# A change to a kernel

A Trainium2 kernel in raw Bass. Each change is traced through the code before it is run; then its result is given, and at the end why.

## The inputs

From the reference program:

~~~python
kernel_name = 'mk_adaln_d1_jaxref_r8_b07b06'
~~~

The reference program's inputs, by name, type and shape:

~~~text
L0_attn_x: float32 [4, 1024, 128]
L0_attn_A_log: float32 [128, 16]
L0_attn_B_param: float32 [128, 16]
L0_attn_C_param: float32 [128, 16]
L0_attn_log_dt: float32 [128]
L0_attn_in_w: float32 [256, 128]
L0_attn_in_b: float32 [256]
L0_attn_out_w: float32 [128, 128]
L0_attn_out_b: float32 [128]
L0_attn_ln_g: float32 [128]
L0_attn_ln_b: float32 [128]
L0_ffn_W_proj: float32 [128, 128]
L0_ffn_b_proj: float32 [128]
L0_ffn_W_gate: float32 [128, 8]
L0_ffn_W1: float32 [8, 128, 512]
L0_ffn_b1: float32 [8, 512]
L0_ffn_ln1_g: float32 [8, 512]
L0_ffn_ln1_b: float32 [8, 512]
L0_ffn_W2: float32 [8, 512, 128]
L0_ffn_b2: float32 [8, 128]
L0_ffn_ln_g: float32 [128]
L0_ffn_ln_b: float32 [128]
L0_c: float32 [4, 128]
L0_wmod: float32 [128, 768]
~~~

## The kernel

This version passes the check below. Parts that the changes do not touch are left out, as marked.

~~~python
import concourse.bass as bass
from concourse import mybir
from contextlib import ExitStack
FP32 = mybir.dt.float32
BF16 = mybir.dt.bfloat16
I32 = mybir.dt.int32
ALU = mybir.AluOpType
ACT = mybir.ActivationFunctionType
AX = mybir.AxisListType
P = 128
B, L, D = 4, 1024, 128
NS = 16
IC = L // P
NT = B * IC
HT = IC // 2
N = B * L
E, H = 8, 512
KC = H // P
CAPACITY = int(2.0 * N / E)
MAX_TILES = N // P + E - 1
QD = 32
JQ = P // QD
LN_EPS = 1e-5
LOG_LO = -18.420680743952367
PJ = D + E
RING = 3
AHEAD = 5
TRING = 6
class Steps:
    def __init__(self, eng, sem):
        self.eng, self.sem, self.base, self.n = eng, sem, 0, 0
    def mark(self, ins):
        ins.then_inc(self.sem, 1)
        self.n += 1
        return self.now()
    def now(self):
        return self.base + self.n
    def settle(self, upto=None):
        self.eng.wait_ge(self.sem, self.now() if upto is None else upto)
    def enter(self, i, per):
        self.start, self.per = self.base + self.n, per
        self.base, self.n = self.start + i * per, 0
    def leave(self, rounds):
        assert self.n == self.per, (self.n, self.per)
        self.base, self.n = self.start + rounds * self.per, 0
def adaln_program(nc, x, A_log, B_param, C_param, log_dt, in_w, in_b, out_w, out_b, ln_g, ln_b,
                  W_proj, b_proj, W_gate, W1, b1, ln1_g, ln1_b, W2, b2, f_ln_g, f_ln_b, c, wmod, out):
    k_pad = nc.dram_tensor("k_pad", [D, 2 * P], FP32, kind="Internal").ap()
    la_rows = nc.dram_tensor("la_rows", [D, NS], FP32, kind="Internal").ap()
    xf_rows = nc.dram_tensor("xf_rows", [N, D], FP32, kind="Internal").ap()
    y_rows = nc.dram_tensor("y_rows", [N, D], FP32, kind="Internal").ap()
    ctx = ExitStack()
    with ctx:
        def sb(name, shape, dt=FP32):
            return ctx.enter_context(nc.sbuf_tensor(name, shape, dt))
        def sem(name):
            return ctx.enter_context(nc.semaphore(name))
        X = sb("X", [P, B, IC, D])
        Hh = sb("Hh", [P, B, IC, D])
        U = sb("U", [P, IC, B, D])
        Z = sb("Z", [P, IC, B, D])
        BIG = sb("BIG", [P, TRING * 4 * JQ * P])
        T = BIG[:, :].rearrange("p (s g j r) -> p s g j r", s=TRING, g=4, j=JQ)
        W1s = BIG[:, 0:E * H].rearrange("p (e h) -> p e h", e=E)
        W2s = BIG[:, E * H:2 * E * H].rearrange("p (e k d) -> p e k d", e=E, k=KC)
        SBk = sb("SBk", [P, QD, JQ, IC * B])
        V = sb("V", [P, QD, P])
        Wst = sb("Wst", [P, (D + 1) * NS])
        XF = U[:, :, :, :].rearrange("p a b d -> p (a b) d")
        KN = SBk[:, 0:NS].rearrange("p g j m -> p g (j m)")
        NR = sb("NR", [P, IC, D])
        NTt = sb("NTt", [P, IC, P])
        YT2 = V[:, 0:IC, :]
        YS = sb("YS", [P, 2, 4, P])
        St = sb("St", [P, IC, QD, B])
        Stmp = sb("Stmp", [P, QD, B])
        MOD = sb("MOD", [P, B, 4, D])
        GT = YS[:, 0]
        GT2 = YS[:, 1]
        GL = sb("GL", [P, B, D])
        GLB = sb("GLB", [P, B, D])
# ... lines 82 to 86 left out
        AL = sb("AL", [P, NS])
        BP = sb("BP", [P, NS])
        CP = sb("CP", [P, NS])
        LD = sb("LD", [P, 1])
        EA = sb("EA", [P, NS])
        DT = sb("DT", [P, 1])
        LA32 = sb("LA32", [P, QD])
        CB32 = sb("CB32", [P, QD])
        LAT = sb("LAT", [P, QD])
        CBT = sb("CBT", [P, QD])
        AQ = sb("AQ", [P, QD])
        KP = sb("KP", [P, 2 * P])
# ... lines 99 to 117 left out
        WPG = sb("WPG", [P, PJ])
        WPB = sb("WPB", [P, B, PJ])
        row_in = sb("row_in", [3, 2 * D])
        row_out = sb("row_out", [3, D])
        row_pj = sb("row_pj", [3, PJ])
        row_pb = sb("row_pb", [3, B * PJ])
        part_in = sb("part_in", [3, 2 * D], BF16)
        part_out = sb("part_out", [3, D], BF16)
        part_pb = sb("part_pb", [3, B * PJ], BF16)
# ... lines 127 to 135 left out
        BR = BIG[0:3, 2 * E * H:2 * E * H + (E * H + E * D) // 2].bitcast(BF16)
# ... lines 137 to 146 left out
        LG = flat_w[:, 0:NT * E].rearrange("p (t e) -> p t e", e=E)
# ... lines 148 to 172 left out
        OR = flat_s[:, 0:NT * P // 2].bitcast(BF16).rearrange("p (t r) -> p t r", t=NT)
        OT = flat_s[:, NT * P // 2:NT * P // 2 + NT * 3 * MAX_TILES // 2].bitcast(BF16).rearrange(
# ... lines 175 to 185 left out
        NH = flat_v[:, 0:RING * H].rearrange("p (u h) -> p u h", u=RING)
        AT = flat_v[:, RING * H:2 * RING * H].rearrange("p (u k q) -> p u k q", u=RING, k=KC)
        XG = flat_v[:, 2 * RING * H:2 * RING * H + RING * D].rearrange("p (u d) -> p u d", u=RING)
        XT = flat_v[:, 2 * RING * H + RING * D:2 * RING * (H + D)].rearrange("p (u d) -> p u d", u=RING)
        FO = flat_w[:, NT * E:NT * E + RING * D].rearrange("p (u d) -> p u d", u=RING)
# ... lines 191 to 194 left out
        PS = ctx.enter_context(nc.psum_tensor("PS", [P, 8, 512], FP32))
# ... lines 196 to 218 left out
        s_aq = sem("chunk_decay_ready")
# ... lines 220 to 228 left out
        s_wge = sem("router_weight_copied")
        s_r2 = sem("projection_bias_products")
        s_r2e = sem("projection_weights_ready")
        s_gl = sem("final_gates_ready")
        s_b3 = sem("bias_parts_ready")
# ... lines 234 to 237 left out
        s_vh = sem("modulated_variances_ready")
        s_rh = sem("modulated_rstds_ready")
        s_nb = sem("norm_shifts_ready")
        s_var1 = sem("hidden_variance_ready")
        s_rsd1 = sem("hidden_rstd_ready")
        s_n = sem("norm_rows_ready")
        s_tp = sem("rows_transposed")
        s_nt = sem("transposes_copied")
        s_uz = sem("in_products")
        s_uze = sem("in_products_used")
        s_sin = sem("chunk_inputs")
        s_st = sem("chunk_states_ready")
        s_sbd = sem("block_states_ready")
        s_in = sem("conv_inside_done")
        s_y = sem("conv_bank_done")
        s_ys = sem("conv_bank_copied")
        s_yt = sem("conv_bank_transposed")
        s_yz = sem("gated_bank_ready")
        s_tp2 = sem("gated_rows_transposed")
        s_nt2 = sem("gated_transposes_copied")
        s_op = sem("out_products")
        s_tp3 = sem("norm2_rows_transposed")
        s_nt3 = sem("norm2_transposes_copied")
        s_pj = sem("projections")
        s_pje = sem("projections_copied")
        s_xf = sem("projected_rows_in_dram")
        s_w12 = sem("expert_weights_loaded")
        s_yzr = sem("expert_rows_zeroed")
        s_m = sem("assignment_ready")
        s_cnt = sem("counts_ready")
# ... lines 268 to 273 left out
        s_g = [sem(f"rows_gathered{u}") for u in range(RING)]
        s_xp = sem("gathered_transposed")
        s_xt = sem("gathered_transpose_copied")
        s_h = sem("hidden_ready")
        s_nh = sem("hidden_normed")
        s_hp = sem("hidden_transposed")
        s_a = sem("gelu_ready")
        s_o = sem("expert_out")
        s_f = sem("expert_rows_ready")
        s_sc = [sem(f"rows_scattered{u}") for u in range(RING)]
        s_x1 = sem("x1_ready")
        s_x1b = sem("x1_shifted")
        s_yl = [sem(f"expert_rows_loaded{b}") for b in range(B)]
        s_res = sem("result_ready")
        s_out = sem("result_stored")
        s_dve = sem("dve_steps")
        s_pool = sem("pool_steps")
        def pb_product(b):
            return PS[0:3, 0, 0:PJ] if b == B - 1 else PS[0:3, 1, 64 + b * PJ:64 + b * PJ + PJ]
        def bc(ap, shape):
            return ap.to_broadcast(shape)
        block = ctx.enter_context(nc.Block())
        @block.sync
        def _(sp):
            with nc.allow_non_contiguous_dma("small vectors"):
                for dst, src in ((AL[:], A_log), (LD[:], log_dt.rearrange("(d a) -> d a", a=1)),
                                 (BP[:], B_param), (CP[:], C_param)):
                    sp.dma_start(dst, src).then_inc(s_ssm, 16)
                for b in range(B):
                    sp.dma_start(X[:, b], x[b].rearrange("(i p) d -> p i d", p=P)).then_inc(s_x if b else s_x0, 16)
                for dst, src in ((outw, out_w), (wpr[:], W_proj), (wgt[:], W_gate),
                                 (bpc[:], b_proj.rearrange("(d a) -> d a", a=1)),
                                 (lngc[:], ln_g.rearrange("(d a) -> d a", a=1)),
                                 (lnbc[:], ln_b.rearrange("(d a) -> d a", a=1)),
                                 (row_in[:], bass.AP(tensor=in_b.tensor, offset=0, ap=[[0, 3], [1, 2 * D]])),
                                 (row_out[:], bass.AP(tensor=out_b.tensor, offset=0, ap=[[0, 3], [1, D]])),
                                 (row_pj[:, 0:D], bass.AP(tensor=b_proj.tensor, offset=0, ap=[[0, 3], [1, D]]))):
                    sp.dma_start(dst, src).then_inc(s_w, 16)
            sp.wait_ge(s_la, 1)
            sp.dma_start(la_rows, LA32[:, 0:NS]).then_inc(s_ld, 16)
            sp.wait_ge(s_ld, 16)
            sp.dma_start(Wst[:, 0:D * NS],
                         bass.AP(tensor=la_rows.tensor, offset=0, ap=[[0, P], [1, D * NS]])).then_inc(s_lb, 16)
            sp.wait_ge(s_kp, 1)
            sp.dma_start(k_pad, KP[:]).then_inc(s_kd, 16)
            for dst, src in ((gb1[:, 0, :], ln1_g.rearrange("e (k p) -> (e k) p", p=P)),
                             (gb1[:, 1, :], ln1_b.rearrange("e (k p) -> (e k) p", p=P)),
                             (b1n[:], b1.rearrange("e (k p) -> (e k) p", p=P)), (b2n[:], b2)):
                sp.dma_start(dst, src).then_inc(s_e, 16)
            for m, src in enumerate((f_ln_g, f_ln_b)):
                sp.dma_start(lngb[:, m, :], bass.AP(tensor=src.tensor, offset=0, ap=[[0, P], [1, D]])
                             ).then_inc(s_bc, 16)
            def toeplitz(k):
                for j in range(JQ):
                    src = bass.AP(tensor=k_pad.tensor, offset=(QD * j + 4 * k) * 2 * P,
                                  ap=[[1, P], [2 * P, 4], [1, P]])
                    sp.dma_start(T[:, k % TRING, :, j, :], src).then_inc(s_t[k], 16)
            sp.wait_ge(s_kd, 16)
            for k in range(TRING):
                toeplitz(k)
            sp.wait_ge(s_sbz, 2 * B)
            sp.dma_start(y_rows.rearrange("(p t) d -> p (t d)", p=P),
                         SBk[:].rearrange("p g j m -> p (g j m)")).then_inc(s_yzr, 16)
            for k in range(TRING, 8):
                sp.wait_ge(s_in, k - TRING + 1)
                toeplitz(k)
            sp.wait_ge(s_y, 8)
            sp.dma_start(W1s, W1.rearrange("e d h -> d e h")).then_inc(s_w12, 16)
            sp.dma_start(W2s, W2.rearrange("e (k q) d -> q e k d", q=P)).then_inc(s_w12, 16)
            sp.wait_ge(s_b3, 2)
            for q in range(3):
                sp.dma_start(BR1[q:q + 1].rearrange("p e h -> p (e h)"), b1p[:, q, :]).then_inc(s_br, 16)
                sp.dma_start(BR2[q:q + 1].rearrange("p e d -> p (e d)"), b2p[:, q, :]).then_inc(s_br, 16)
            for b in range(B):
                sp.wait_ge(s_pje, 2 * b + 2)
                sp.dma_start(xf_rows[b * L:(b + 1) * L].rearrange("(i p) d -> p i d", p=P),
                             XF[:, b * IC:(b + 1) * IC, :]).then_inc(s_xf, 16)
            for u in range(RING):
                sp.wait_ge(s_sc[u], 16 * (MAX_TILES // RING))
            for b in range(B):
                sp.dma_start(U[:, b * 2:(b + 1) * 2].rearrange("p a b d -> p (a b) d"),
                             y_rows[b * L:(b + 1) * L].rearrange("(i p) d -> p i d", p=P)).then_inc(s_yl[b], 16)
            for b in range(B):
                sp.wait_ge(s_res, b + 1)
                sp.dma_start(out[b].rearrange("(i p) d -> p i d", p=P), Hh[:, b]).then_inc(s_out, 16)
            sp.wait_ge(s_out, 16 * B)
        @block.gpsimd
        def _(pool):
            g = nc.gpsimd
            step = Steps(pool, s_pool)
            def count_up(dst, n, base, per, channel):
                return g.iota(dst, pattern=[[per, n]], base=base, channel_multiplier=channel,
                              allow_small_or_imprecise_dtypes=True)
            step.mark(g.memset(ident[:], 0.0))
            step.mark(g.memset(onesb[:], 1.0))
            count_up(iota_d[:], P, P - 1, -1, 0)
            count_up(iota_d1[:], P, P, -1, 0)
            count_up(part[:], 1, 0, 0, 1)
# ... lines 372 to 377 left out
            g.memset(ones3[:], 1.0).then_inc(s_one, 1)
            pool.wait_ge(s_iota, 1)
            pool.wait_ge(s_one, 1)
            pool.wait_ge(s_la, 2)
            def v_exponents(c):
                n = QD // 4
                g.tensor_tensor(V[:, c * n:c * n + n, :], bc(iota_d1[:].unsqueeze(1), [P, n, P]),
                                bc(LAT[:, c * n:c * n + n].unsqueeze(2), [P, n, P]), ALU.mult).then_inc(s_vl, 1)
            def rstd(w, h, ready, done, count):
                pool.wait_ge(ready, count)
                g.tensor_tensor(rs[:, w, h, :], ve[:, w, h, :], half[:, 0:HT], ALU.pow).then_inc(done, 1)
            def zero_states(q):
                n = QD // (2 * B)
                g.memset(SBk[:, n * q:n * q + n].rearrange("p g j m -> p (g j m)"), 0.0).then_inc(s_sbz, 1)
            v_exponents(0)
            v_exponents(1)
# ... lines 394 to 396 left out
            v_exponents(3)
            pool.wait_ge(s_kp, 1)
            zero_states(0)
            def norm_step(q, h, clear):
                if clear:
                    pool.wait_ge(s_n, q - 2)
                rstd(1, 1 - h, s_vh, s_rh, q)
                rstd(0, 1 - h, s_vx, s_rx, q + 2)
                zero_states(q)
            for q in range(1, 2 * B - 1):
                norm_step(q, q % 2, q > 2)
            pool.wait_ge(s_n, 5)
            rstd(1, 0, s_vh, s_rh, 2 * B - 1)
            zero_states(2 * B - 1)
            pool.wait_ge(s_n, 6)
            rstd(1, 1, s_vh, s_rh, 2 * B)
            count_up(iota_b[:], P, 0, 1, 0)
# ... lines 414 to 422 left out
            g.affine_select(out=lower[:], in_=onesb[:], pattern=[[1, P]], compare_op=ALU.is_gt, fill=0.0,
                            base=0, channel_multiplier=-1).then_inc(s_one, 1)
            pool.wait_ge(s_gl, 1)
            for q in range(2 * B):
                pool.wait_ge(s_n, 2 * B + q - 1)
                rstd(1, q % 2, s_vh, s_rh, 2 * B + q + 1)
                b, t = q // 2, HT * (q % 2)
                g.tensor_tensor(Hh[:, b, t:t + HT], X[:, b, t:t + HT], bc(GLB[:, b:b + 1, :], [P, HT, D]),
                                ALU.add).then_inc(s_x1b, 1)
            pool.wait_ge(s_idx, 1)
            pool.wait_ge(s_xf, 16 * B)
            pool.wait_ge(s_yzr, 16)
            def gather(t):
                u = t % RING
                if t >= RING:
                    pool.wait_ge(s_xp, t - RING + 1)
                pool.indirect_dma_start(out=XG[:, u, :], out_offset=None, in_=xf_rows,
                                        in_offset=bass.IndirectOffsetOnAxis(ap=idgi[:, t:t + 1], axis=0),
                                        bounds_check=N - 1, oob_is_err=False).then_inc(s_g[u], 16)
            def scatter(t):
                pool.wait_ge(s_f, t + 1)
                pool.indirect_dma_start(out=y_rows, out_offset=bass.IndirectOffsetOnAxis(ap=idsi[:, t:t + 1], axis=0),
                                        in_=FO[:, t % RING, :], in_offset=None,
                                        bounds_check=N - 1, oob_is_err=False).then_inc(s_sc[t % RING], 16)
            for t in range(AHEAD):
                gather(t)
            for t in range(MAX_TILES + RING + 1):
                if t < MAX_TILES + RING:
                    pool.wait_ge(s_var1, t + 1)
                    g.tensor_tensor(rs1[:, t % RING, :], ve1[:, t % RING, :], half[:, 0:2],
                                    ALU.pow).then_inc(s_rsd1, 1)
                if t + AHEAD < MAX_TILES:
                    gather(t + AHEAD)
                if t > RING:
                    scatter(t - RING - 1)
        @block.scalar
        def _(act):
            a = nc.scalar
            with nc.allow_non_contiguous_dma("c transposed"):
                act.dma_start(cT[:], c.rearrange("b d -> d b")).then_inc(s_c, 16)
            act.dma_start(wm, wmod.rearrange("k (m d) -> k m d", m=6)).then_inc(s_wm, 16)
            act.dma_start(inw, in_w.rearrange("(a p) d -> p a d", p=P)).then_inc(s_w0, 16)
            act.wait_ge(s_ssm, 64)
            a.activation(EA[:], AL[:], ACT.Exp)
            a.activation(DT[:], LD[:], ACT.Exp).then_inc(s_ea, 1)
            act.wait_ge(s_c, 16)
            a.activation(scT[:], cT[:], ACT.Silu).then_inc(s_silu, 1)
            act.wait_ge(s_kl, 1)
            a.activation(KN, KN, ACT.Exp).then_inc(s_ke, 1)
            act.wait_ge(s_ptr, 1)
            a.copy(inwT[:], PS[:, 0, 0:2 * D])
            a.copy(outwT[:], PS[:, 0, 2 * D:3 * D])
            a.copy(wprT, PS[:, 0, 3 * D:4 * D]).then_inc(s_etr, 1)
            for b in range(B):
                act.wait_ge(s_mod, b + 1)
# ... lines 478 to 480 left out
            act.wait_ge(s_mod, B + 1)
            a.copy(MOD[:, :, 3, :], PS[:, 6, :].rearrange("p (b d) -> p b d", b=B)).then_inc(s_me, 1)
            a.activation(AQ[:], LAT[:], ACT.Exp, scale=float(P)).then_inc(s_aq, 1)
            act.wait_ge(s_lb, 16)
            a.activation(Wst[:, 0:D * NS], Wst[:, 0:D * NS], ACT.Exp,
# ... lines 486 to 488 left out
            def tiles(buf, b, h):
                return buf[:, bass.ds(b, 1), HT * h:HT * h + HT, :].rearrange("p a i d -> p (a i) d")
            def normed(src, b, h, before, turned, clear):
                q = 2 * b + h
                act.wait_ge(s_nb, before + q + 1)
                if clear:
                    act.wait_ge(turned, q - 1)
                for i in range(HT):
                    last = a.activation(NR[:, HT * h + i, :], tiles(src, b, h)[:, i, :], ACT.Identity,
                                        bias=nb[:, h, i:i + 1], scale=rs[:, 1, h, i:i + 1])
                last.then_inc(s_n, 1)
            def turned(b, h):
                act.wait_ge(s_tp, 2 * b + h + 1)
                a.copy(NTt[:, HT * h:HT * h + HT, :], PS[:, h, :]).then_inc(s_nt, 1)
            def split_uz(b, h):
                act.wait_ge(s_uz, 2 * b + h + 1)
                src = PS[:, 2 + 2 * h:4 + 2 * h, :].rearrange("p k (a c) -> p (k a) c", a=2)
                a.copy(U[:, HT * h:HT * h + HT, bass.ds(b, 1), :].rearrange("p i a d -> p (i a) d"), src[:, :, 0:D])
                a.activation(Z[:, HT * h:HT * h + HT, bass.ds(b, 1), :].rearrange("p i a d -> p (i a) d"),
                             src[:, :, D:2 * D], ACT.Silu).then_inc(s_uze, 1)
            act.wait_ge(s_r1, 1)
            normed(Hh, 0, 0, 0, s_tp, False)
            turned(0, 0)
            normed(Hh, 0, 1, 0, s_tp, False)
            split_uz(0, 0)
            turned(0, 1)
            with nc.scalar.Fori(1, B) as b:
                normed(Hh, b, 0, 0, s_tp, True)
                split_uz(b - 1, 1)
                turned(b, 0)
                normed(Hh, b, 1, 0, s_tp, True)
                split_uz(b, 0)
                turned(b, 1)
            split_uz(B - 1, 1)
            act.wait_ge(s_ptr, 2)
            a.copy(gb1T[:].rearrange("p m e k -> p (m e k)"), PS[:, 1, 0:2 * QD]).then_inc(s_etr, 1)
            act.wait_ge(s_st, 1)
            act.wait_ge(s_yzr, 16)
            for j in (2, 3):
                a.copy(SBk[QD * j:QD * j + QD, :, j, :].rearrange("p g (i b) -> p i g b", b=B),
                       St[QD * j:QD * j + QD]).then_inc(s_sbd, 1)
            for k in range(8):
                act.wait_ge(s_y, k + 1)
                if k >= 2:
                    act.wait_ge(s_yt, k - 1)
                dst = YS[:, k % 2, :, P - 1:P]
                dst = bass.AP(tensor=dst.tensor, offset=dst.offset, ap=[*dst.ap[:-1], [-1, P]])
                a.copy(dst, PS[:, k, :].rearrange("p (g q) -> p g q", g=4)).then_inc(s_ys, 1)
            def gated(q):
                h = q % 2
                act.wait_ge(s_tp2, q + 1)
                if q >= 2:
                    act.wait_ge(s_op, q - 1)
                a.copy(YT2[:, HT * h:HT * h + HT, :], PS[:, h, :]).then_inc(s_nt2, 1)
            def projected(q):
                act.wait_ge(s_pj, q + 1)
                src = PS[:, 6:8, :].rearrange("p k (a c) -> p (k a) c", a=2)
                a.copy(XF[:, HT * q:HT * q + HT, :], src[:, :, 0:D])
                a.copy(LG[:, HT * q:HT * q + HT, :], src[:, :, D:PJ]).then_inc(s_pje, 1)
            def turned2(q):
                h = q % 2
                act.wait_ge(s_tp3, q + 1)
                a.copy(NTt[:, HT * h:HT * h + HT, :], PS[:, 4 + h, :]).then_inc(s_nt3, 1)
            gated(0)
            for q in range(2 * B + 3):
# ... lines 554 to 563 left out
            def copy_xt(t, u, first):
                act.wait_ge(s_xp, t + 1)
                if not first:
                    act.wait_ge(s_h, t - RING + 1)
                a.copy(XT[:, u, :], PS[:, 4, 0:P]).then_inc(s_xt, 1)
            def gelu(t, u, first):
                e = act.value_load(texpi[0:1, bass.ds(t, 1)], min_val=0, max_val=E - 1)
                act.wait_ge(s_hp, t + 1)
                if not first:
                    act.wait_ge(s_o, t - RING + 1)
                for k in range(KC):
                    a.activation(AT[:, u, k, :], PS[:, 3, P * k:P * k + P], ACT.Gelu,
                                 bias=gb1T[:, 1, bass.ds(e, 1), k],
                                 scale=gb1T[:, 0, bass.ds(e, 1), k]).then_inc(s_a, 1)
# ... lines 578 to 590 left out
        def _(dve):
# ... lines 592 to 612 left out
            def tiles(buf, b, h):
                return buf[:, bass.ds(b, 1), HT * h:HT * h + HT, :].rearrange("p a i d -> p (a i) d")
            def row_stats(src, w, h):
                c = 4 * w + 2 * h
                v.memset(tick[:, c:c + 1], 0.0)
                for i in range(HT):
                    last = v.bn_stats(st[:, w, h, i, :], src[:, i, :])
                return last
            def row_means(w, h):
                c = 4 * w + 2 * h + 1
                v.memset(tick[:, c:c + 1], 0.0)
                for i in range(HT):
                    last = v.bn_aggr(mv[:, w, h, i, :], st[:, w, h, i, :])
                return last
            def row_vars(w, h):
                return v.tensor_scalar(ve[:, w, h, :], mv[:, w, h, :, 1], LN_EPS, None, ALU.add)
            def shifts(h):
                return v.scalar_tensor_tensor(nb[:, h, :], mv[:, 1, h, :, 0], -1.0, rs[:, 1, h, :],
                                              ALU.mult, ALU.mult)
            def modulate(b, h, first=False, last=False):
# ... lines 633 to 664 left out
                step.mark(row_stats(dst, 1, h))
            def three_parts(row, part_row, tmp):
                for m in range(2):
                    step.mark(v.tensor_copy(tmp, row))
                    step.settle()
                    step.mark(v.scalar_tensor_tensor(row, tmp, below[:, m:m + 1], row, ALU.mult, ALU.add))
                    step.settle()
                return v.tensor_copy(part_row, row)
# ... lines 673 to 682 left out
            step.settle()
            v.tensor_reduce(KP[:, 0:P], KN.rearrange("p n l -> p l n"), AX.X, ALU.add).then_inc(s_kp, 1)
            modulate(0, 0, first=True)
            dve.wait_ge(s_w, 144)
# ... lines 687 to 690 left out
            step.settle()
            three_parts(row_in[:], part_in[:], part_in[:]).then_inc(s_r1e, 1)
            dve.wait_ge(s_x, 16 * (B - 1))
            dve.wait_ge(s_me, B)
# ... lines 695 to 703 left out
            row_vars(1, 1).then_inc(s_vh, 1)
            dve.wait_ge(s_rh, 2 * B)
            shifts(1).then_inc(s_nb, 1)
            step.mark(v.tensor_copy(cbsT[:, 0, :], PS[:, 7, 256:260]))
            step.mark(v.tensor_scalar(cbsT[:, 1, :], PS[:, 7, 260:264], 1.0, None, ALU.add))
            step.mark(v.tensor_copy(WPG[:, 0:D], wpr[:]))
            step.mark(v.tensor_copy(WPG[:, D:PJ], PS[:, 7, 264:272]))
            step.mark(v.tensor_copy(row_pj[:, D:PJ], PS[0:3, 7, 272:280]))
            step.settle()
            for b in range(B):
                last = v.tensor_scalar(WPB[:, b, :], WPG[:], cbsT[:, 1, b:b + 1], None, ALU.mult)
            last.then_inc(s_wge, 1)
            dve.wait_ge(s_r2, 1)
            for b in range(B):
                last = v.tensor_tensor(row_pb[:, b * PJ:b * PJ + PJ], row_pj[:],
                                       pb_product(b), ALU.add)
            step.mark(last)
            step.settle()
            step.mark(three_parts(row_out[:], part_out[:], part_out[:]))
            three_parts(row_pb[:], part_pb[:], part_pb[:]).then_inc(s_r2e, 1)
            dve.wait_ge(s_me, B + 1)
            for m in (2, 3):
                step.mark(v.scalar_tensor_tensor(GT, MOD[:, :, m, :], -1.0, MOD[:, :, m, :], ALU.mult, ALU.max))
                step.mark(v.tensor_scalar(GT2, MOD[:, :, m, :], 0.0, 2.0, ALU.is_ge, ALU.mult))
                step.settle()
                step.mark(v.tensor_scalar(GT2, GT2, -1.0, None, ALU.add))
                step.mark(v.tensor_scalar(GT, GT, 0.25, None, ALU.max))
                step.settle()
                step.mark(v.tensor_tensor(MOD[:, :, m, :], GT, GT2, ALU.mult))
                step.settle()
            dve.wait_ge(s_bc, 32)
            v.tensor_tensor(GL[:], MOD[:, :, 3, :], bc(lngb[:, 0:1, :], [P, B, D]), ALU.mult)
            v.tensor_tensor(GLB[:], MOD[:, :, 3, :], bc(lngb[:, 1:2, :], [P, B, D]), ALU.mult).then_inc(s_gl, 1)
            dve.wait_ge(s_e, 64)
            for nat, rest, parts in ((b1n, b1r, b1p), (b2n, b2r, b2p)):
                step.mark(v.tensor_copy(parts[:, 0, :], nat[:]))
                step.settle()
                step.mark(v.tensor_tensor(rest[:], nat[:], parts[:, 0, :], ALU.subtract))
                step.settle()
                step.mark(v.tensor_copy(parts[:, 1, :], rest[:]))
                step.settle()
                step.mark(v.tensor_tensor(rest[:], rest[:], parts[:, 1, :], ALU.subtract))
                step.settle()
                v.tensor_copy(parts[:, 2, :], rest[:]).then_inc(s_b3, 1)
            step.mark(v.memset(St[:, 0], 0.0))
            dve.wait_ge(s_aq, 1)
            dve.wait_ge(s_sin, 2)
            sin = PS[:, 6:8, :].rearrange("p k (g i b) -> p i (k g) b", i=IC, b=B)
            step.settle()
            step.mark(v.tensor_copy(St[:, 1], sin[:, 0]))
            step.settle()
            for i in range(1, IC - 1):
                step.mark(v.tensor_tensor(Stmp[:], St[:, i], bc(AQ[:].unsqueeze(2), [P, QD, B]), ALU.mult))
                step.settle()
                last = v.tensor_tensor(St[:, i + 1], Stmp[:], sin[:, i], ALU.add)
                if i < IC - 2:
                    step.mark(last)
                    step.settle()
            step.mark(last)
            step.settle()
            v.tensor_tensor(St[:].rearrange("p i g b -> p g i b"), St[:].rearrange("p i g b -> p g i b"),
                            bc(CBT[:].unsqueeze(2).unsqueeze(3), [P, QD, IC, B]), ALU.mult).then_inc(s_st, 1)
            dve.wait_ge(s_st, 1)
            dve.wait_ge(s_yzr, 16)
            for j in (0, 1):
                v.tensor_copy(SBk[QD * j:QD * j + QD, :, j, :].rearrange("p g (i b) -> p i g b", b=B),
                              St[QD * j:QD * j + QD]).then_inc(s_sbd, 1)
            for k in range(8):
                dve.wait_ge(s_yt, k + 1)
                zk = Z[:].rearrange("p i b (j g) -> p g j (i b)", g=QD)[:, 4 * k:4 * k + 4]
                src = PS[:, k, :].rearrange("p (g j m) -> p g j m", g=4, j=JQ)
                for g4 in range(4):
                    last = v.tensor_tensor(zk[:, g4], src[:, g4], zk[:, g4], ALU.mult)
                last.then_inc(s_yz, 1)
            def mixer_out(b, h, first=False):
                q, o = 2 * b + h, 1 - h
                hb, xb = tiles(Hh, b, h), tiles(X, b, h)
                before = step.now()
                dve.wait_ge(s_op, q + 1)
                summed = step.mark(v.tensor_tensor(hb, PS[:, 2 + h, :].rearrange("p (i d) -> p i d", d=D), hb,
                                                   ALU.add))
                if not first:
                    step.settle(before)
                    means = step.mark(row_means(1, o))
                step.settle(summed)
                clipped = step.mark(v.tensor_scalar(hb, hb, 10.0, -10.0, ALU.min, ALU.max))
                if not first:
                    step.settle(means)
                    row_vars(1, o).then_inc(s_vh, 1)
                step.settle(clipped)
                gated = step.mark(v.tensor_tensor(hb, hb, bc(MOD[:, bass.ds(b, 1), 2, :], [P, HT, D]), ALU.mult))
                step.settle(gated)
                v.tensor_tensor(xb, xb, hb, ALU.add).then_inc(s_x1, 1)
                if not first:
                    dve.wait_ge(s_rh, 2 * B + q)
# ... lines 799 to 883 left out
            for c4 in range(4):
                v.tensor_tensor(OR[:, n * c4:n * c4 + n], bc(iota_b[:].unsqueeze(1), [P, n, P]),
                                bc(rowb[:, n * c4:n * c4 + n].unsqueeze(2), [P, n, P]), ALU.is_equal).then_inc(s_oh, 1)
                if c4 == 0:
                    dve.wait_ge(s_ot, 1)
# ... lines 889 to 902 left out
            def expert_step(t, u, rounds=None):
                static = isinstance(t, int)
                hidden, rows = not static or t < MAX_TILES, not static or RING <= t < MAX_TILES + RING
                stats = hidden or rows
                pairs = slice(0, 2) if hidden and rows else slice(0, 1) if hidden else slice(1, 2)
                if hidden:
                    dve.wait_ge(s_h, t + 1)
                    last = v.bn_stats(st1[:, u, 0, :], PS[:, u, :])
                if rows:
                    dve.wait_ge(s_o, t - RING + 1)
                    last = v.bn_stats(st1[:, u, 1, :], PS[:, 5 + u, 0:D])
                if stats:
                    step.mark(last)
                if not static or 1 <= t <= MAX_TILES:
                    dve.wait_ge(s_rsd1, t)
                    if not static or t > RING:
                        dve.wait_ge(s_hp, t - RING)
                    w = (u - 1) % RING
                    v.tensor_scalar(NH[:, w, :], PS[:, w, :], mv1[:, w, 0, 0:1], rs1[:, w, 0:1],
                                    ALU.subtract, ALU.mult).then_inc(s_nh, 1)
                if stats:
                    step.settle()
                    v.memset(tick[:, 0:1], 0.0)
                    for q in (0, 1)[pairs]:
                        last = v.bn_aggr(mv1[:, u, q, :], st1[:, u, q, :])
                    step.mark(last)
                if not static or t > RING:
                    w = (u - 1) % RING
                    dve.wait_ge(s_rsd1, t)
                    if rounds is not None:
                        dve.wait_ge(s_sc[w], 16 * rounds)
                    v.tensor_scalar(FO[:, w, :], PS[:, 5 + w, 0:D], mv1[:, w, 1, 0:1], rs1[:, w, 1:2],
                                    ALU.subtract, ALU.mult).then_inc(s_f, 1)
                if stats:
                    step.settle()
                    v.tensor_scalar(ve1[:, u, pairs], mv1[:, u, pairs, 1], LN_EPS, None, ALU.add).then_inc(s_var1, 1)
            step.mark(v.memset(ve1[:], 1.0))
            step.settle()
            def rounds_at(t):
                done = (t - RING - 1) // RING
                return done if done > 0 else None
            for t in range(3 * RING):
                expert_step(t, t % RING, rounds_at(t))
            with nc.vector.Fori(3, MAX_TILES // RING) as i:
                step.enter(i - 3, 2 * RING)
                for u in range(RING):
                    expert_step(RING * i + u, u, i - 1 if u else i - 2)
                step.leave(MAX_TILES // RING - 3)
            for t in range(MAX_TILES, MAX_TILES + RING + 1):
                expert_step(t, t % RING, rounds_at(t))
            dve.wait_ge(s_x1b, 2 * B)
            for b in range(B):
                yb = U[:, b * 2:(b + 1) * 2].rearrange("p a b d -> p (a b) d")
                dve.wait_ge(s_yl[b], 16)
                step.mark(v.tensor_tensor(yb, yb, bc(GL[:, b:b + 1, :], [P, IC, D]), ALU.mult))
                step.settle()
                v.tensor_tensor(Hh[:, b], Hh[:, b], yb, ALU.add).then_inc(s_res, 1)
        @block.tensor
        def _(pe):
            m = nc.tensor
            pe.wait_ge(s_id, 1)
            pe.wait_ge(s_w0, 16)
            m.transpose(PS[:, 0, 0:D], inw[:, 0, :], ident[:])
            m.transpose(PS[:, 0, D:2 * D], inw[:, 1, :], ident[:])
            pe.wait_ge(s_silu, 1)
            pe.wait_ge(s_wm, 16)
            wmf = wm.rearrange("p m d -> p (m d)")
            for b in range(B):
                m.matmul(PS[:, 2 + b, 0:3 * D], bc(scT[:, b:b + 1], [P, P]), wmf[:, 0:3 * D],
                         start=True, stop=True).then_inc(s_mod, 1)
                if b == 0:
# ... lines 974 to 976 left out
            for b in range(B):
                last = m.matmul(PS[:, 6, b * D:b * D + D], bc(scT[:, b:b + 1], [P, P]), wm[:, 5, :],
                                start=True, stop=True)
            last.then_inc(s_mod, 1)
# ... lines 981 to 984 left out
            m.matmul(PS[:, 7, 264:272], wprT, wgt[:], start=True, stop=True)
            m.matmul(PS[0:3, 7, 272:280], bc(bpc[:], [P, 3]), wgt[:], start=True, stop=True).then_inc(s_r1, 1)
            def rows_turn(h, q):
                pe.wait_ge(s_n, q + 1)
                for i in range(HT):
                    last = m.transpose(PS[:, h, P * i:P * i + P], NR[:, HT * h + i, :], ident[:])
                last.then_inc(s_tp, 1)
            def in_products(h, q, clear):
                pe.wait_ge(s_nt, q + 1)
                if clear:
                    pe.wait_ge(s_uze, q - 1)
                for i in range(HT):
                    dst = PS[:, 2 + 2 * h + i // 2, i % 2 * 256:i % 2 * 256 + 256]
                    m.matmul(dst, NTt[:, HT * h + i, :], inwG[:], start=True, stop=False)
                    last = m.matmul(dst, ones3[:], part_in[:], start=False, stop=True)
                last.then_inc(s_uz, 1)
# ... lines 1001 to 1016 left out
            for b in range(B):
                last = m.matmul(pb_product(b), bc(cbsT[:, 0, b:b + 1], [P, 3]), WPG[:], start=True, stop=True)
            last.then_inc(s_r2, 1)
            pe.wait_ge(s_uze, 2 * B)
            pe.wait_ge(s_wst, 1)
            pe.wait_ge(s_me, B + 1)
            Um = U[:].rearrange("p i b d -> p (i b) d")
            for g in range(QD):
                for j in range(JQ):
                    d = QD * j + g
                    last = m.matmul(PS[QD * j:QD * j + QD, 6 + g // 16, g % 16 * QD:g % 16 * QD + QD],
                                    Wst[:, d * NS:d * NS + QD], Um[:, :, d], start=True, stop=True,
                                    skip_group_check=True)
                if g % 16 == 15:
                    last.then_inc(s_sin, 1)
            pe.wait_ge(s_r2e, 1)
            def inside(k):
                pe.wait_ge(s_t[k], 16 * JQ)
                for g in range(4 * k, 4 * k + 4):
                    for j in range(JQ):
                        last = m.matmul(PS[QD * j:QD * j + QD, k, g % 4 * P:g % 4 * P + P], Um[:, :, QD * j + g],
                                 T[:, k % TRING, g % 4, j, :], start=(g % 4 == 0), stop=False, skip_group_check=True)
                last.then_inc(s_in, 1)
            def between(k):
                for g in range(4 * k, 4 * k + 4):
                    last = m.matmul(PS[:, k, g % 4 * P:g % 4 * P + P], SBk[:, g].rearrange("p j m -> p (j m)"),
                                    V[:, g, :], start=False, stop=True, skip_group_check=True)
                last.then_inc(s_y, 1)
            def back(k):
                pe.wait_ge(s_ys, k + 1)
                for g in range(4):
                    last = m.transpose(PS[:, k, P * g:P * g + P], YS[:, k % 2, g, :], ident[:])
                last.then_inc(s_yt, 1)
            for k in range(6):
                inside(k)
            pe.wait_ge(s_sbd, JQ)
            pe.wait_ge(s_v, 1)
            for k in range(8):
                if k >= 6:
                    inside(k)
                between(k)
                if k:
                    back(k - 1)
            back(7)
            def gated_turn(q):
                for i in range(HT):
                    last = m.transpose(PS[:, q % 2, P * i:P * i + P], Z[:, HT * (q % 2) + i, q // 2, :], ident[:])
                last.then_inc(s_tp2, 1)
            def gated_out(q):
                h = q % 2
                pe.wait_ge(s_nt2, q + 1)
                if q >= 2:
                    pe.wait_ge(s_x1, q - 1)
                for i in range(HT):
                    dst = PS[:, 2 + h, P * i:P * i + P]
                    m.matmul(dst, YT2[:, HT * h + i, :], outwT[:], start=True, stop=False)
                    last = m.matmul(dst, ones3[:], part_out[:], start=False, stop=True)
                last.then_inc(s_op, 1)
            def rows_turn2(q):
                pe.wait_ge(s_n, 2 * B + q + 1)
                for i in range(HT):
                    last = m.transpose(PS[:, 4 + q % 2, P * i:P * i + P], NR[:, HT * (q % 2) + i, :], ident[:])
                last.then_inc(s_tp3, 1)
            def project(q):
                b = q // 2
                pe.wait_ge(s_nt3, q + 1)
                if q:
                    pe.wait_ge(s_pje, q)
                for i in range(HT):
                    dst = PS[:, 6 + i // 2, i % 2 * 256:i % 2 * 256 + PJ]
                    m.matmul(dst, NTt[:, HT * (q % 2) + i, :], WPB[:, b, :], start=True, stop=False)
                    last = m.matmul(dst, ones3[:], part_pb[:, b * PJ:b * PJ + PJ], start=False, stop=True)
                last.then_inc(s_pj, 1)
# ... lines 1090 to 1112 left out
            def rows_in(t, u, rounds):
                pe.wait_ge(s_g[u], 16 * rounds)
                m.transpose(PS[:, 4, 0:P], XG[:, u, :], ident[:]).then_inc(s_xp, 1)
            def experts(i, name):
                regs = [pe.alloc_register(f"experts_{name}{q}") for q in range(2 * RING)]
                pe.load(regs, texpr[0:1, bass.ds(i, 1), 0:2 * RING].rearrange("p a c -> p (a c)"))
                return [pe.snap(r, donate=True, min_val=0, max_val=E - 1) for r in regs]
            def up(t, u, e):
                pe.wait_ge(s_xt, t + 1)
                m.matmul(PS[:, u, :], XT[:, u, :], W1s[:, bass.ds(e, 1), :].rearrange("p a h -> p (a h)"),
                         start=True, stop=False)
                m.matmul(PS[:, u, :], ones3[:], BR1[:, bass.ds(e, 1), :].rearrange("p a h -> p (a h)"),
                         start=False, stop=True).then_inc(s_h, 1)
            def turn(t, u):
                pe.wait_ge(s_nh, t + 1)
                for k in range(KC):
                    last = m.transpose(PS[:, 3, P * k:P * k + P], NH[:, u, P * k:P * k + P], ident[:])
                last.then_inc(s_hp, 1)
            def down(t, u, e, first):
                dst = PS[:, 5 + u, 0:D]
                if not first:
                    pe.wait_ge(s_f, t - RING + 1)
                for k in range(KC):
                    pe.wait_ge(s_a, KC * t + k + 1)
                    m.matmul(dst, AT[:, u, k, :], W2s[:, bass.ds(e, 1), k, :].rearrange("p a d -> p (a d)"),
                             start=(k == 0), stop=False)
                m.matmul(dst, ones3[:], BR2[:, bass.ds(e, 1), :].rearrange("p a d -> p (a d)"),
                         start=False, stop=True).then_inc(s_o, 1)
            def tile_step(t, u, i, e):
                static = isinstance(i, int)
                if not static or t + 2 < MAX_TILES:
                    up(t + 2, (u + 2) % RING, e[u + RING])
                if not static or t + RING < MAX_TILES:
                    rows_in(t + RING, u, i + 2)
                if not static or t >= 1:
                    down(t - 1, (u - 1) % RING, e[u], static and t - 1 < RING)
                turn(t, u)
# ... lines 1150 to 1174 left out
_INS = ['L0_attn_x', 'L0_attn_A_log', 'L0_attn_B_param', 'L0_attn_C_param', 'L0_attn_log_dt', 'L0_attn_in_w',
# ... lines 1176 to 1178 left out
_OUTS = [((4, 1024, 128), 'float32')]
def kernel(**inputs):
# ... lines 1181 to 1186 left out
    for name in _INS:
        a = _np.ascontiguousarray(inputs[name])
        arrays[f"in_{name}_dram"] = a
        args.append(nc.dram_tensor(f"in_{name}_dram", a.shape, _mybir.dt.from_np(a.dtype), kind="ExternalInput").ap())
    for i, (shape, dtype) in enumerate(_OUTS):
        dt = _mybir.dt.from_np(_np.dtype(dtype))
        args.append(nc.dram_tensor(f"out_{i}_dram", shape, dt, kind="ExternalOutput").ap())
# ... lines 1194 to 1198 left out
~~~

## The check

Each version is built for the chip and then run in the instruction-level simulator with its race detector on. The run must end, and the outputs must be finite and agree with the reference within bounds. A version can fail by a data race, a semaphore race, a deadlock, NaN or inf, wrong values, a read of memory that it has not written, or a refusal by the build. The simulator fills memory that was never written with NaN and refuses most reads of bytes that still belong to an earlier tile.

## Change 1, to the kernel above

~~~diff
--- before.py
+++ after.py
@@ -23,6 +23,7 @@
 LN_EPS = 1e-5
 LOG_LO = -18.420680743952367
 PJ = D + E
+POOL_UNITS = (1, 4)
 RING = 3
 AHEAD = 5
 TRING = 6
@@ -283,13 +284,16 @@
         s_sc = [sem(f"rows_scattered{u}") for u in range(RING)]
         s_x1 = sem("x1_ready")
         s_x1b = sem("x1_shifted")
-        s_yl = [sem(f"expert_rows_loaded{b}") for b in range(B)]
-        s_res = sem("result_ready")
+        s_yl = [sem(f"expert_rows_loaded{q}") for q in range(2 * B)]
+        s_fm = sem("pool_final_product")
+        s_res = [sem(f"result_ready{q}") for q in range(2 * B)]
         s_out = sem("result_stored")
         s_dve = sem("dve_steps")
         s_pool = sem("pool_steps")
         def pb_product(b):
             return PS[0:3, 0, 0:PJ] if b == B - 1 else PS[0:3, 1, 64 + b * PJ:64 + b * PJ + PJ]
+        def final_rows(q):
+            return U[:, q]
         def bc(ap, shape):
             return ap.to_broadcast(shape)
         block = ctx.enter_context(nc.Block())
@@ -350,13 +354,15 @@
                              XF[:, b * IC:(b + 1) * IC, :]).then_inc(s_xf, 16)
             for u in range(RING):
                 sp.wait_ge(s_sc[u], 16 * (MAX_TILES // RING))
-            for b in range(B):
-                sp.dma_start(U[:, b * 2:(b + 1) * 2].rearrange("p a b d -> p (a b) d"),
-                             y_rows[b * L:(b + 1) * L].rearrange("(i p) d -> p i d", p=P)).then_inc(s_yl[b], 16)
-            for b in range(B):
-                sp.wait_ge(s_res, b + 1)
-                sp.dma_start(out[b].rearrange("(i p) d -> p i d", p=P), Hh[:, b]).then_inc(s_out, 16)
-            sp.wait_ge(s_out, 16 * B)
+            for q in range(2 * B):
+                sp.dma_start(final_rows(q), y_rows[q * HT * P:(q + 1) * HT * P].rearrange("(i p) d -> p i d", p=P)
+                             ).then_inc(s_yl[q], 16)
+            for q in range(2 * B):
+                sp.wait_ge(s_res[q], 1)
+                b, i = q // 2, HT * (q % 2)
+                sp.dma_start(out[b, i * P:(i + HT) * P].rearrange("(i p) d -> p i d", p=P),
+                             Hh[:, b, i:i + HT]).then_inc(s_out, 16)
+            sp.wait_ge(s_out, 16 * 2 * B)
         @block.gpsimd
         def _(pool):
             g = nc.gpsimd
@@ -455,6 +461,13 @@
                     gather(t + AHEAD)
                 if t > RING:
                     scatter(t - RING - 1)
+            for n, q in enumerate(POOL_UNITS):
+                pool.wait_ge(s_yl[q], 16)
+                yb = final_rows(q)
+                g.tensor_tensor(yb, yb, bc(GL[:, q // 2:q // 2 + 1, :], [P, HT, D]), ALU.mult).then_inc(s_fm, 1)
+                pool.wait_ge(s_fm, n + 1)
+                hb = Hh[:, q // 2, HT * (q % 2):HT * (q % 2) + HT]
+                g.tensor_tensor(hb, hb, yb, ALU.add).then_inc(s_res[q], 1)
         @block.scalar
         def _(act):
             a = nc.scalar
@@ -522,11 +535,13 @@
             split_uz(B - 1, 1)
             act.wait_ge(s_ptr, 2)
             a.copy(gb1T[:].rearrange("p m e k -> p (m e k)"), PS[:, 1, 0:2 * QD]).then_inc(s_etr, 1)
-            act.wait_ge(s_st, 1)
             act.wait_ge(s_yzr, 16)
-            for j in (2, 3):
-                a.copy(SBk[QD * j:QD * j + QD, :, j, :].rearrange("p g (i b) -> p i g b", b=B),
-                       St[QD * j:QD * j + QD]).then_inc(s_sbd, 1)
+            for c2 in range(2):
+                act.wait_ge(s_st, c2 + 1)
+                half_g = slice(16 * c2, 16 * c2 + 16)
+                for j in (2, 3):
+                    a.copy(SBk[QD * j:QD * j + QD, half_g, j, :].rearrange("p g (i b) -> p i g b", b=B),
+                           St[QD * j:QD * j + QD, :, half_g]).then_inc(s_sbd, 1)
             for k in range(8):
                 act.wait_ge(s_y, k + 1)
                 if k >= 2:
@@ -721,6 +736,29 @@
             step.settle()
             step.mark(three_parts(row_out[:], part_out[:], part_out[:]))
             three_parts(row_pb[:], part_pb[:], part_pb[:]).then_inc(s_r2e, 1)
+            step.mark(v.memset(St[:, 0], 0.0))
+            dve.wait_ge(s_aq, 1)
+            for c in range(2):
+                dve.wait_ge(s_sin, c + 1)
+                half_g = slice(16 * c, 16 * c + 16)
+                sin = PS[:, 6 + c, :].rearrange("p (g i b) -> p i g b", i=IC, b=B)
+                S, decay, tmp = St[:, :, half_g], bc(AQ[:, half_g].unsqueeze(2), [P, 16, B]), Stmp[:, half_g]
+                step.mark(v.tensor_copy(S[:, 1], sin[:, 0]))
+                step.settle()
+                for i in range(1, IC - 1):
+                    step.mark(v.tensor_tensor(tmp, S[:, i], decay, ALU.mult))
+                    step.settle()
+                    step.mark(v.tensor_tensor(S[:, i + 1], tmp, sin[:, i], ALU.add))
+                    step.settle()
+                S = S.rearrange("p i g b -> p g i b")
+                v.tensor_tensor(S, S, bc(CBT[:, half_g].unsqueeze(2).unsqueeze(3), [P, 16, IC, B]),
+                                ALU.mult).then_inc(s_st, 1)
+                dve.wait_ge(s_st, c + 1)
+                if c == 0:
+                    dve.wait_ge(s_yzr, 16)
+                for j in (0, 1):
+                    v.tensor_copy(SBk[QD * j:QD * j + QD, half_g, j, :].rearrange("p g (i b) -> p i g b", b=B),
+                                  St[QD * j:QD * j + QD, :, half_g]).then_inc(s_sbd, 1)
             dve.wait_ge(s_me, B + 1)
             for m in (2, 3):
                 step.mark(v.scalar_tensor_tensor(GT, MOD[:, :, m, :], -1.0, MOD[:, :, m, :], ALU.mult, ALU.max))
@@ -745,29 +783,6 @@
                 step.mark(v.tensor_tensor(rest[:], rest[:], parts[:, 1, :], ALU.subtract))
                 step.settle()
                 v.tensor_copy(parts[:, 2, :], rest[:]).then_inc(s_b3, 1)
-            step.mark(v.memset(St[:, 0], 0.0))
-            dve.wait_ge(s_aq, 1)
-            dve.wait_ge(s_sin, 2)
-            sin = PS[:, 6:8, :].rearrange("p k (g i b) -> p i (k g) b", i=IC, b=B)
-            step.settle()
-            step.mark(v.tensor_copy(St[:, 1], sin[:, 0]))
-            step.settle()
-            for i in range(1, IC - 1):
-                step.mark(v.tensor_tensor(Stmp[:], St[:, i], bc(AQ[:].unsqueeze(2), [P, QD, B]), ALU.mult))
-                step.settle()
-                last = v.tensor_tensor(St[:, i + 1], Stmp[:], sin[:, i], ALU.add)
-                if i < IC - 2:
-                    step.mark(last)
-                    step.settle()
-            step.mark(last)
-            step.settle()
-            v.tensor_tensor(St[:].rearrange("p i g b -> p g i b"), St[:].rearrange("p i g b -> p g i b"),
-                            bc(CBT[:].unsqueeze(2).unsqueeze(3), [P, QD, IC, B]), ALU.mult).then_inc(s_st, 1)
-            dve.wait_ge(s_st, 1)
-            dve.wait_ge(s_yzr, 16)
-            for j in (0, 1):
-                v.tensor_copy(SBk[QD * j:QD * j + QD, :, j, :].rearrange("p g (i b) -> p i g b", b=B),
-                              St[QD * j:QD * j + QD]).then_inc(s_sbd, 1)
             for k in range(8):
                 dve.wait_ge(s_yt, k + 1)
                 zk = Z[:].rearrange("p i b (j g) -> p g j (i b)", g=QD)[:, 4 * k:4 * k + 4]
@@ -951,12 +966,14 @@
             for t in range(MAX_TILES, MAX_TILES + RING + 1):
                 expert_step(t, t % RING, rounds_at(t))
             dve.wait_ge(s_x1b, 2 * B)
-            for b in range(B):
-                yb = U[:, b * 2:(b + 1) * 2].rearrange("p a b d -> p (a b) d")
-                dve.wait_ge(s_yl[b], 16)
-                step.mark(v.tensor_tensor(yb, yb, bc(GL[:, b:b + 1, :], [P, IC, D]), ALU.mult))
+            last_units = [q for q in range(2 * B) if q not in POOL_UNITS]
+            for q in last_units:
+                dve.wait_ge(s_yl[q], 16)
+                yb = final_rows(q)
+                step.mark(v.tensor_tensor(yb, yb, bc(GL[:, q // 2:q // 2 + 1, :], [P, HT, D]), ALU.mult))
                 step.settle()
-                v.tensor_tensor(Hh[:, b], Hh[:, b], yb, ALU.add).then_inc(s_res, 1)
+                hb = Hh[:, q // 2, HT * (q % 2):HT * (q % 2) + HT]
+                v.tensor_tensor(hb, hb, yb, ALU.add).then_inc(s_res[q], 1)
         @block.tensor
         def _(pe):
             m = nc.tensor
@@ -1038,6 +1055,8 @@
                                  T[:, k % TRING, g % 4, j, :], start=(g % 4 == 0), stop=False, skip_group_check=True)
                 last.then_inc(s_in, 1)
             def between(k):
+                if k % 4 == 0:
+                    pe.wait_ge(s_sbd, 2 * JQ if k else JQ)
                 for g in range(4 * k, 4 * k + 4):
                     last = m.matmul(PS[:, k, g % 4 * P:g % 4 * P + P], SBk[:, g].rearrange("p j m -> p (j m)"),
                                     V[:, g, :], start=False, stop=True, skip_group_check=True)
@@ -1049,7 +1068,6 @@
                 last.then_inc(s_yt, 1)
             for k in range(6):
                 inside(k)
-            pe.wait_ge(s_sbd, JQ)
             pe.wait_ge(s_v, 1)
             for k in range(8):
                 if k >= 6:
~~~

### Trace

1. The diff, hunk by hunk.
   - `POOL_UNITS = (1, 4)` is a new constant.
   - `s_yl` and `s_res` become lists of eight; `s_fm` is new; `final_rows(q)` is `U[:, q]`.
   - SP loads and stores in eight half-batch units.
   - Pool takes final units 1 and 4, touching `U`, `GL`, `Hh`.
   - ACT copies `St` to `SBk` in two g-halves: four `s_sbd` increments, after `s_st` 1 and 2.
   - DVE's state scan moves ahead of the `MOD` loop and splits over PSUM banks 6 and 7: two `s_st`, four `s_sbd` increments.
   - The old scan, after the `s_b3` copies, goes.
   - DVE's final loop covers the other six units.
   - PE's single `pe.wait_ge(s_sbd, JQ)` becomes a wait for 4 at `between(0)` and 8 at `between(4)`.

2. Final units. `U[:, q]` is `[P, B, D]`, 4 by 128 per partition, matching `HT = 4` rows of 128. Unit q covers DRAM rows 512q to 512q+511; q=1 is the second half of batch 0 and q=4 the first half of batch 2. The store uses `q // 2` and `HT * (q % 2)`: unit 7 gives b=3, i=4. Each unit has one load, its own `s_yl[q]` and one `s_res[q]` increment, so no wait mixes writers. The final wait is 128 for eight stores. These ranges close.

3. Does Pool read `Hh` and `GL` after their writers? Pool itself wrote the shifted `Hh` earlier, incrementing `s_x1b`, and nothing is printed between that waits for `s_x1b` on Pool. The `s_yl[q]` load, however, follows SP's wait on all `s_sc`, which follow `s_f` from DVE's expert phase, and DVE raises `s_f` only after its waits for `s_rsd1`, which Pool's compute after the `Hh` writes increments. `GL` is covered by `pool.wait_ge(s_gl, 1)`, whose increment rides on the `GLB` product right after `GL`. DVE is in order, so `GL`'s write precedes it. Pool's product and sum are separated by `s_fm` n+1. Operands are all SBUF, legal for Pool.

4. The scan. For c=0, `sin = PS[:, 6, :]` is viewed as (g 16)(i 8)(b 4) = 512, one bank; c=1 reads bank 7. PE increments `s_sin` at g=15 and g=31, in program order, so `s_sin` 1 means bank 6 is complete while PE fills bank 7. No shared bank. The c=0 trip writes `S[:, 1]`, then i=1..6 writes `S[:, 2..7]`, each marked and settled. `St[:, 0]` is memset and settled before the scaling by `CBT`. Values match the old recurrence over each half.

5. May PE overwrite banks 6 and 7 too early? `inside(k)` for k=0..5 uses banks 0..5. `inside(6)` comes after `between(4)`'s wait for 8, which is the full total of increments. Both DVE halves are then done. This closes.

6. Does the move create a cycle? DVE's scan waits on `s_aq` (ACT, early), `s_sin` (PE, which needs `s_uze`, `s_wst`, `s_me`) and `s_yzr` (SP, after `s_sbz`). None of the printed producers waits on `s_gl` or `s_b3` first. `s_r2e` is issued before the scan and PE waits for it after `s_sin`. No cycle shows.

7. Who can meet PE's wait for 4? Writers of `s_sbd`:
   - DVE c=0: `.then_inc(s_sbd, 1)` for j=0, 1, two increments.
   - ACT c2=0: j=2, 3, two increments, after `s_st` 1.
   - DVE c=1: two more.
   - ACT c2=1: two more, after `s_st` 2.

   `between(0)` has `pe.wait_ge(s_sbd, ... JQ)`, that is 4, meaning DVE 2 plus ACT 2 of the first half. Does anything keep DVE's c=1 pair behind ACT's c2=0 pair? Between them DVE waits only on `s_sin` 2 (PE), its own `s_dve` steps and `s_st` 2, which is its own. No DVE wait names an ACT copy. So 2 + 2 from DVE alone is 4 while ACT has written neither partitions 64–127 nor j=2, 3 of g 0..15.

   The opposite mix, 4 from ACT and none from DVE, is excluded: ACT's second pair needs `s_st` 2, issued after DVE's first copies on an in-order queue.

8. Consequence. `between(0)` reads `SBk[:, g]` across all partitions and j for g=0..3. With the wait met by DVE alone, it may read zeroed states that ACT is still to overwrite. The Trainium skill's overview page says the engines run in parallel and synchronize only through semaphores, so typical speed (ACT's pair is likely quicker than a second scan) orders nothing. At threshold 4 the count does not identify its increments; the old wait for 4 was the entire total and did. This is a wait that different increments can meet.

9. The moved block also had an aliasing role. `GT = YS[:, 0]` and `GT2 = YS[:, 1]` are scratch in the `for m in (2, 3)` loop. In the old order that loop preceded `s_st`, hence `s_sbd`, `between(0)`, `s_y` and ACT's `a.copy(dst, ...)` into `YS[:, k % 2]`. In the new order the loop follows the DVE copies. ACT needs only `s_y` 1 to write `YS[:, 0]`, and for k<2 waits on nothing else. `s_y` 1 needs `s_sbd` 4, and no wait printed on ACT or PE names the loop's end (`s_gl` goes to Pool).

10. So DVE's writes and reads of `GT` and `GT2` are unordered with ACT's `YS` writes and with `back`'s transposes. That is a second fault, a data race, also able to corrupt values. In DVE program order it begins after the c=1 `s_sbd` increments, so the ambiguous count of step 7 arises earlier.

11. Remaining place: `tmp = Stmp[:, half_g]` and the half slices of `SBk` are disjoint per c, so DVE's c=1 writes do not touch g 0..15 that PE reads in `between(0..3)`. `between(4..7)` reads g 16..31 after the full 8. The left-out parts include DVE lines around `mixer_out`, but they come after these accesses.

12. Ranking. Two faults stand on printed lines: the shared `s_sbd` with an intermediate threshold, unordered between ACT and DVE, and the `YS` scratch reuse. The semaphore is met first, at `between(0)`, before ACT touches `YS`. The forecast is a semaphore race on `s_sbd`, with a data race on `YS` the close alternative.

Verdict before the run: it fails with a semaphore race (chance of passing: 4 in 100).

### Result

The version failed with a semaphore race.

~~~text
SemaphoreRace: DVE (I-2074) increments semaphore 161:block_states_ready from 4 to 5 and is not ordered after PE (I-3058)'s wait for it >= 4, which can be met by Activation (I-854) (incremented it to 1), Activation (I-855) (incremented it to 2) and also by Activation (I-854) (incremented it to 1) and this update: on hardware the wait may pass after either.
~~~

## Trying a fix

Step 7 found this: `s_sbd` 161's wait for 4 (PE I-3058) can count ACT's I-854 and I-855 or DVE's I-2074, the 4-to-5 update. Each half needs its own count of four. Steps 9 and 10 add the `GT`/`YS` overlap, which needs ACT to wait for `s_gl`.

~~~diff
--- before.py
+++ after.py
@@ -249,5 +249,5 @@
         s_sin = sem("chunk_inputs")
         s_st = sem("chunk_states_ready")
-        s_sbd = sem("block_states_ready")
+        s_sbd = [sem(f"block_states_ready{c}") for c in range(2)]
         s_in = sem("conv_inside_done")
         s_y = sem("conv_bank_done")
@@ -542,5 +542,6 @@
                 for j in (2, 3):
                     a.copy(SBk[QD * j:QD * j + QD, half_g, j, :].rearrange("p g (i b) -> p i g b", b=B),
-                           St[QD * j:QD * j + QD, :, half_g]).then_inc(s_sbd, 1)
+                           St[QD * j:QD * j + QD, :, half_g]).then_inc(s_sbd[c2], 1)
+            act.wait_ge(s_gl, 1)
             for k in range(8):
                 act.wait_ge(s_y, k + 1)
@@ -759,5 +760,5 @@
                 for j in (0, 1):
                     v.tensor_copy(SBk[QD * j:QD * j + QD, half_g, j, :].rearrange("p g (i b) -> p i g b", b=B),
-                                  St[QD * j:QD * j + QD, :, half_g]).then_inc(s_sbd, 1)
+                                  St[QD * j:QD * j + QD, :, half_g]).then_inc(s_sbd[c], 1)
             dve.wait_ge(s_me, B + 1)
             for m in (2, 3):
@@ -1057,5 +1058,5 @@
             def between(k):
                 if k % 4 == 0:
-                    pe.wait_ge(s_sbd, 2 * JQ if k else JQ)
+                    pe.wait_ge(s_sbd[k // 4], JQ)
                 for g in range(4 * k, 4 * k + 4):
                     last = m.matmul(PS[:, k, g % 4 * P:g % 4 * P + P], SBk[:, g].rearrange("p j m -> p (j m)"),
~~~

Each half's semaphore receives exactly two DVE and two ACT increments, so its wait for 4 names all of them. The wait for `s_gl` puts ACT's first `YS` write after the settled `GT` loop; DVE reaches `s_gl` without waiting for ACT's bank copies, so no cycle shows. One more semaphore is used. What remains is scratch sharing in left-out lines, or Pool's final read of `Hh` without a wait on `s_x1b`. Chance of passing: 77 in 100.

The patched version passed the check.

The pass confirms that the patched version has no semaphore race on `s_sbd`; no chip run was made. Step 7's fault is cured. In the try, "or DVE's `I-2074`" is loose: the message's second set keeps `I-854` and replaces only `I-855`. The `s_gl` wait was not tested alone. It gives up overlap of ACT's bank copies with DVE's `GT` loop, and also with the `GL` and `GLB` products.

## Why change 1 failed

By the check's rule for a wait for at least a count, an uncounted increment is safe if it is ordered after the wait, or after the increments that the wait counted; DVE's second-half copy is ordered after neither. Before the change the 4 was the whole total, so nothing could stand in.

On a chip, an early pass lets PE read `SBk` slices still zero. It needs at least the second of ACT's two copies to lag DVE's whole second scan; no chip run shows it.

The trace in hindsight. The forecast before the run was right. Step 7 decided it: no DVE wait names an ACT copy, and 4 is not the total. The message shows a mix of three DVE increments and one from ACT; step 7's four from DVE is another mix that the same code allows.

Step 9 is false in "ACT needs only `s_y` 1": the ACT queue must also first pass `act.wait_ge(s_st, c2 + 1)` at 2. The increment that meets that wait comes before DVE's `GT` loop, so the `YS` hazard stands on the printed lines.

No result settles that second fault, since no version was run with only the `s_sbd` split. The patched version excludes it: the loop stays after the scan, and ACT waits for `s_gl` before its first `YS` write.

The steps that decide the semaphore race rest on printed lines.

To carry over. When a change splits a phase into halves and a wait then asks for only part of a semaphore's total, check whether one engine's later-half increments can stand in for another engine's missing first-half ones. When the block is also moved, check which scratch reuse its old place ordered.
